# A change to a kernel

A Trainium2 kernel in raw Bass. Each change is traced through the code before it is run; then its result is given, and at the end why.

## The inputs

From the reference program:

~~~python
kernel_name = 'mk_decoder_postln_d1_seqx_r8_27a9ef'
~~~

The reference program's inputs, by name, type and shape:

~~~text
x: float32 [32, 128, 128]
ctx_1024: float32 [32, 128, 128]
L0_attn_W_in: float32 [512, 128]
L0_attn_conv_w: float32 [256, 1, 4]
L0_attn_conv_b: float32 [256]
L0_attn_W_x: float32 [96, 256]
L0_attn_W_dt: float32 [256, 64]
L0_attn_b_dt: float32 [256]
L0_attn_A_log: float32 [256, 16]
L0_attn_D_skip: float32 [256]
L0_attn_W_out: float32 [128, 256]
L0_xattn_W_Q: float32 [128, 128]
L0_xattn_W_K: float32 [128, 128]
L0_xattn_W_V: float32 [128, 128]
L0_xattn_W_O: float32 [128, 128]
L0_ffn_w_red: float32 [128, 16]
L0_ffn_wg: float32 [8, 16]
L0_ffn_w1: float32 [8, 128, 512]
L0_ffn_b1: float32 [8, 512]
L0_ffn_w2: float32 [8, 512, 128]
L0_ffn_b2: float32 [8, 128]
~~~

## The kernel

This version passes the check below. Parts that the changes do not touch are left out, as marked.

~~~python
from contextlib import ExitStack
import numpy as np
import concourse.bass as bass
from concourse import mybir
ALU = mybir.AluOpType
ACT = mybir.ActivationFunctionType
AX = mybir.AxisListType
F32 = mybir.dt.float32
BF16 = mybir.dt.bfloat16
I32 = mybir.dt.int32
U32 = mybir.dt.uint32
P = 128
NSEQ = 32
UB = 4
UN = NSEQ // UB
UT = UB * P
H, DH = 8, 16
EI, NST, RANK = 256, 16, 64
NE, FF = 8, 512
FC = FF // P
TOK = NSEQ * P
CAP = TOK + P
ROW = P + 2
NT = TOK // P + NE - 1
GT = 3
NG = NT // GT
QR = P // UB
EPS = 1e-5
def at_least(eng, sem, n):
    if isinstance(n, int) and n <= 0:
        return
    eng.wait_ge(sem, n)
class Chain:
    def __init__(self, eng, sem):
        self.eng, self.sem, self.done, self.n = eng, sem, 0, 0
    def __call__(self, ins):
        self.n += 1
        ins.then_inc(self.sem, 1)
        self.eng.wait_ge(self.sem, self.done + self.n)
    def enter(self, rounds, per_round):
        self.before, self.per_round = self.done + self.n, per_round
        self.done, self.n = self.before + rounds * per_round, 0
    def leave(self, rounds):
        assert self.n == self.per_round, f"a round has {self.n} steps"
        self.done, self.n = self.before + rounds * self.per_round, 0
def decoder_program(nc, x_t, x_tok, ctx_t, wz_t, wx_t, wdt_t, small, a_log, wout_t, wqkvo_t,
                    wred_t, wg, w1, w2, b12, consts, out):
    ctx = ExitStack()
    with ctx:
        def sb(name, shape, dt=F32):
            return ctx.enter_context(nc.sbuf_tensor(name, shape, dt))
        def sem(name):
            return ctx.enter_context(nc.semaphore(name))
        lists = nc.dram_tensor("expert_lists", [(NE + 1) * CAP, ROW], F32, kind="Internal").ap()
        bias_parts = nc.dram_tensor("bias_parts", [3, NE * (FF + P)], BF16, kind="Internal").ap()
        ps = ctx.enter_context(nc.psum_tensor("ps", [P, 8, 512], F32))
# ... lines 57 to 62 left out
        CW = 2 * P + 8 + 32 + 4 + 39 * 8 + 4
# ... lines 64 to 73 left out
        ones3 = sb("ones3", [P, P], BF16)
        ones_f = sb("ones_f", [P, P])
        mh = sb("mh", [P, 4])
        dbc = sb("dbc", [P, 96]); dlt = sb("dlt", [RANK, 1])
        v = sb("v", [P, 14, 2]); dn = sb("dn", [P, 8, 2 * NST])
        yd = sb("yd", [P, 2, P]); wsum = sb("wsum", [P, 2, P])
        wr = sb("wr", [P, NE]); g8 = sb("g8", [NE, 20]); wgT = sb("wgT", [16, NE])
        xt = sb("xt", [P, 2, UT]); xk = sb("xk", [P, 2, UT]); ct_in = sb("ct_in", [P, 2, UT])
        zs = sb("zs", [P, 2, UT]); sg = sb("sg", [P, 2, UT]); g = sb("g", [P, 2, UT])
        xs = sb("xs", [P, UB, P]); st = sb("st", [P, UB, 6]); mv = sb("mv", [P, 4, UB])
        ve = sb("ve", [P, UB]); rs = sb("rs", [P, UB]); nb = sb("nb", [P, UB])
        xs2 = sb("xs2", [P, UB, P]); st2 = sb("st2", [P, UB, 6]); mv2 = sb("mv2", [P, 4, UB])
        ve2 = sb("ve2", [P, UB]); rs2 = sb("rs2", [P, UB]); nb2 = sb("nb2", [P, UB])
        x1 = sb("x1", [P, UB, P]); x1r = sb("x1r", [P, 2, UB, P]); x1T = sb("x1T", [P, UT])
        qbd = sb("qbd", [P, 2, H, UB, P]); kt = sb("kt", [P, UB, P])
        VW = H * (P + DH)
        vbd = sb("vbd", [P, 2, UB, VW])
        mx = sb("mx", [P, P]); E = sb("E", [P, 4, H, P]); se = sb("se", [P, 2, P])
        pw = E[:, :, :, :].rearrange("p j h q -> p (j h) q")
        re = sb("re", [P, 2, P]); ctT = sb("ctT", [P, UB, P])
        x2 = sb("x2", [P, 2, UB, ROW]); x2T = sb("x2T", [P, UB, P])
        df = sb("df", [P, UB, NE]); er = sb("er", [P, UB, NE]); rk = sb("rk", [P, UB, NE])
        r4 = sb("r4", [P, 6, UB]); oh = sb("oh", [P, UB, NE], BF16)
        seen = sb("seen", [P, 2, NE], BF16); cu = sb("cu", [P, NE]); pr = sb("pr", [P, UB, NE])
        idx = sb("idx", [P, 2, UB], U32)
        pad = sb("pad", [P, ROW]); tailx = sb("tailx", [QR, UB], U32)
        tb = sb("tb", [1, 12, NT]); cn = sb("cn", [P, 8, NE]); cni = sb("cni", [1, NE], I32)
        ge = sb("ge", [1, 2, NT * NE]); tab = sb("tab", [1, 2, NT], I32); pad_at = sb("pad_at", [1, NE], I32)
        BW = NE * (FF + P) // P
        bf = sb("bf", [P, 3, BW]); bp = sb("bp", [P, 3, BW], BF16)
        bias = sb("bias", [P, NE * (FF + P)], BF16)
        NX = 2 * GT
        xr = sb("xr", [P, NX, ROW]); xrT = sb("xrT", [P, GT, P])
        q0 = qbd[:, 0, :, :, :].rearrange("p h b q -> p (h b q)")
        q1 = qbd[:, 1, :, :, :].rearrange("p h b q -> p (h b q)")
        hg = q0[:, 0:GT * FF].rearrange("p (s f) -> p s f", s=GT)
        hT = q0[:, GT * FF:2 * GT * FF].rearrange("p (s f) -> p s f", s=GT)
        rsd = q1[:, 0:NX * P].rearrange("p (s f) -> p s f", s=NX)
        ot = q1[:, NX * P:2 * NX * P].rearrange("p (s f) -> p s f", s=NX)
        tix = sb("tix", [P, NX], U32)
        tnew = sb("tnew", [P, NX], U32)
        st3 = sb("st3", [P, NX, 6]); mv3 = sb("mv3", [P, 4, NX])
        ve3 = sb("ve3", [P, NX]); rs3 = sb("rs3", [P, NX]); nb3 = sb("nb3", [P, NX])
        S = {n: sem(n) for n in (
            "consts_in weights_in experts_in bias_in bias_out bias_back memset_done ones_done mix_rows mix_rows_copied "
            "delta_pre delta_raw exp_a exp_b ln_c dax yd_ready router_norm router_pow wg_turned wgT_ready "
            "router_mm wr_ready "
            "z_ready z_copied z_scaled gate_ready g_ready mixed ln1_var ln1_rstd ln1_shift x1_ready x1_kept x1T_ready "
            "x1T_copied q_ready qbd_ready k_ready k_copied v_ready v_copied "
            "scores  shifted exp_ready recip_ready attn_ready ctx_ready ctx_copied "
            "proj ln2_sum ln2_var ln2_rstd ln2_shift x2_ready x2T_ready x2T_copied logits diff_ready "
            "gate_exp onehot pos_ready idx_ready pads_out pad_ready counts table_ready "
            "dve act pool rowT rowT_copied hidden gelu hidT hidT_copied y_ready res_ready var3 rstd3 "
            "shift3 out_ready").split()}
        xt_in = [sem(f"xt_in{p}") for p in range(2)]
        xk_in = [sem(f"xk_in{p}") for p in range(2)]
        ct_in_s = [sem(f"ctx_in{p}") for p in range(2)]
        rows_out = [sem(f"rows_out{k}") for k in range(2 * UB)]
        rows_in = [sem(f"rows_in{k}") for k in range(NX)]
        final_out = [sem(f"final_out{k}") for k in range(NX)]
        def schedule(eng, unit, chain=None, per_round=0):
            for a in (-2, -1, 0, 1):
                unit(a, a // 2, a % 2, range(a, a + 1))
            with eng.Fori(1, 3) as k:
                if chain:
                    chain.enter(k - 1, per_round)
                unit(2 * k, k, 0, range(2, 5))
                unit(2 * k + 1, k, 1, range(3, 6))
                if chain:
                    chain.leave(2)
            for a in (6, 7, 8, 9):
                unit(a, a // 2, a % 2, range(a, a + 1))
        def runs(which, shift):
            return 0 <= which[0] + shift < UN
        def schedule2(eng, group, chain=None, per_round=0):
            for n in range(5):
                group(n, n // 2, n % 2)
            with eng.Fori(2, NG // 2 - 1) as k:
                if chain:
                    chain.enter(k - 2, per_round)
                group(2 * k + 1, k, 1)
                group(2 * k + 2, k + 1, 0)
                if chain:
                    chain.leave(NG // 2 - 3)
            for n in range(NG - 2, NG + 2):
                group(n, n // 2, n % 2)
        block = ctx.enter_context(nc.Block())
        @block.sync
        def _(sp):
            def load(n, par):
                cols = bass.ds(n * UT, UT)
                at_least(sp, S["z_ready"], n - 1 if not isinstance(n, int) or n > 1 else 0)
                sp.dma_start(xt[:, par, :], x_t[:, cols]).then_inc(xt_in[par], 16)
                at_least(sp, S["ln1_var"], n - 1 if not isinstance(n, int) or n > 1 else 0)
                sp.dma_start(xk[:, par, :], x_tok[:, cols]).then_inc(xk_in[par], 16)
                at_least(sp, S["v_ready"], n - 1 if not isinstance(n, int) or n > 1 else 0)
                sp.dma_start(ct_in[:, par, :], ctx_t[:, cols]).then_inc(ct_in_s[par], 16)
            sp.dma_start(wx[:, :, :], wx_t).then_inc(S["consts_in"], 16)
            sp.dma_start(wdt[:, :], wdt_t).then_inc(S["consts_in"], 16)
            sp.dma_start(sm[:, :], small).then_inc(S["consts_in"], 16)
            sp.dma_start(alog[:, :, :], a_log).then_inc(S["consts_in"], 16)
            sp.dma_start(cst[:, :], consts).then_inc(S["consts_in"], 16)
            sp.dma_start(wz[:, :], wz_t).then_inc(S["weights_in"], 16)
            load(0, 0)
            sp.dma_start(wout[:, :, :], wout_t).then_inc(S["weights_in"], 16)
            sp.dma_start(wqkvo[:, :, :], wqkvo_t).then_inc(S["weights_in"], 16)
            sp.dma_start(wred[:, :], wred_t).then_inc(S["weights_in"], 16)
            sp.dma_start(wgs[:, :], wg).then_inc(S["weights_in"], 16)
            load(1, 1)
            sp.dma_start(bf[:, 0, :], b12).then_inc(S["bias_in"], 16)
            sp.dma_start(w1s[:, :], w1).then_inc(S["experts_in"], 16)
            sp.dma_start(w2s[:, :], w2).then_inc(S["experts_in"], 16)
            sp.wait_ge(S["bias_out"], 1)
            sp.dma_start(bias_parts.rearrange("k (p f) -> p k f", p=P), bp[:, :, :]).then_inc(S["bias_back"], 16)
            sp.wait_ge(S["bias_back"], 16)
            sp.wait_ge(S["memset_done"], 4)
            sp.dma_start(bias[0:3, :], bias_parts).then_inc(S["bias_back"], 16)
            with sp.Fori(1, UN // 2) as k:
                load(2 * k, 0)
                load(2 * k + 1, 1)
            sp.wait_ge(S["pad_ready"], 1)
            sp.wait_ge(S["counts"], 2)
            for e in range(NE // 2):
                at = sp.value_load(pad_at[0:1, e:e + 1], min_val=0, max_val=NE * CAP)
                sp.dma_start(lists[bass.ds(at, P), :], pad[:, :]).then_inc(S["pads_out"], 16)
            sp.wait_ge(S["table_ready"], 1)
            for n, q in enumerate(rows_out):
                sp.wait_ge(q, 16 * (UN // 2 + n // UB))
            sp.wait_ge(S["pads_out"], 16 * NE)
            def group(n, k, par):
                if isinstance(n, int) and n >= NG:
                    return
                for s in range(GT):
                    t = n * GT + s
                    slot = par * GT + s
                    if not (isinstance(n, int) and n < 2):
                        at_least(sp, S["res_ready"], t - NX + 1)
                    at = sp.value_load(tab[0:1, 0, bass.ds(t, 1)], min_val=0, max_val=NE * CAP)
                    sp.dma_start(xr[:, slot, :], lists[bass.ds(at, P), :]).then_inc(rows_in[slot], 16)
            group(0, 0, 0)
            group(1, 0, 1)
            with sp.Fori(1, (NG + 1) // 2 - 1) as k:
                group(2 * k, k, 0)
                group(2 * k + 1, k, 1)
            group(NG - 1, NG // 2, 0)
        @block.tensor
        def _(pe):
            mm, tr = nc.tensor.matmul, nc.tensor.transpose
            pe.wait_ge(S["consts_in"], 80)
            pe.wait_ge(S["ones_done"], 1)
            for c in range(2):
                mm(W0[:, 0:96], ones_f[:, :], wx[:, c, :], start=(c == 0), stop=(c == 1))
            for c in range(2):
                last = mm(W1[0:RANK, 0:1], wx[:, c, 0:RANK], ones_f[:, 0:1], start=(c == 0), stop=(c == 1))
            last.then_inc(S["mix_rows"], 1)
            pe.wait_ge(S["mix_rows_copied"], 1)
            for c in range(2):
                last = mm(W2[:, c:c + 1], wdt[:, c * P:(c + 1) * P], dlt[:, :], start=True, stop=True)
            last.then_inc(S["delta_raw"], 1)
            def router():
                pe.wait_ge(S["router_norm"], 2)
                pe.wait_ge(S["weights_in"], 80)
                tr(CT[0:16, 0:NE], g8[:, 0:16], ident[0:NE, 0:NE]).then_inc(S["wg_turned"], 1)
                pe.wait_ge(S["wgT_ready"], 1)
                mm(CT[:, 16:16 + NE], wred[:, :], wgT[:, :], start=True, stop=True).then_inc(S["router_mm"], 1)
            def unit(a, k, par, which):
                z, m, q, r = a + 2, a + 1, a - 1, a - 2
                gate, mix, att, post, route = (runs(which, x) for x in (2, 1, 0, -1, -2))
                mp = 1 - par
                mixer_out = ps[:, 4 + which[0], :] if which[0] < 0 else W0
                def score(i, first):
                    jj = first % UB
                    pp = par if first < UB else mp
                    if first == UB:
                        pe.wait_ge(S["qbd_ready"], m + 1)
                        pe.wait_ge(S["k_copied"], m + 1)
                    at_least(pe, S["shifted"], i - 1)
                    for hh in range(2):
                        last = mm(ps[:, 2 * (jj % 2) + hh, :], kt[:, jj, :],
                                  qbd[:, pp, 4 * hh:4 * hh + 4, jj, :], start=True, stop=True)
                    last.then_inc(S["scores"], 1)
                def context(j):
                    jj, vp = (j - 2) % UB, par if j >= 2 else mp
                    pe.wait_ge(S["attn_ready"], UB * a + j - 1)
                    if j == 2:
                        pe.wait_ge(S["v_copied"], a + 1)
                        at_least(pe, S["ctx_copied"], a)
                    for h in range(H):
                        last = mm(CT[:, jj * P:(jj + 1) * P], vbd[:, vp, jj, h * P:(h + 1) * P],
                                  E[:, jj, h, :], start=(h == 0), stop=(h == H - 1))
                    last.then_inc(S["ctx_ready"], 1)
                if gate:
                    pe.wait_ge(xt_in[par], (k + 2) * 16)
                    if which[0] > 0:
                        at_least(pe, S["ln1_var"], z)
                    if route:
                        pe.wait_ge(S["x2T_copied"], r + 1)
                    if att:
                        pe.wait_ge(S["k_copied"], a + 1)
                    if which[0] == -2:
                        pe.wait_ge(S["weights_in"], 80)
                    mm(W0, wz[:, 0:P], xt[:, par, :], start=True, stop=True)
                    mm(W1, wz[:, P:2 * P], xt[:, par, :], start=True, stop=True).then_inc(S["z_ready"], 1)
                if which[0] == -2:
                    router()
                if post:
                    context(0)
                if att:
                    if which[0] == 0:
                        pe.wait_ge(S["ln1_var"], 2)
                    score(UB * a + 1, 1)
                if post:
                    context(1)
                if mix:
# ... lines 288 to 294 left out
                    last.then_inc(S["x1T_ready"], 1)
                if post:
                    pe.wait_ge(S["ctx_copied"], q + 1)
                    if route:
# ... lines 299 to 306 left out
                if route:
# ... lines 308 to 310 left out
                    mm(pos, before[:, :], oh[:, :, :], start=True, stop=False, **kw)
                    mm(pos, ones_b[:, :], seen[:, mp, :].unsqueeze(1).to_broadcast([P, UB, NE]),
                       start=False, stop=False, **kw)
                    for t in range(1, UB):
# ... lines 315 to 319 left out
                if mix:
                    pe.wait_ge(S["x1T_copied"], m + 1)
                    if post:
                        pe.wait_ge(S["ln2_sum"], q + 1)
                    elif att:
                        pe.wait_ge(S["qbd_ready"], a + 1)
                    if which[0] == -1:
                        pe.wait_ge(S["router_mm"], 1)
                    mm(W2, wqkvo[:, 0, :], x1T[:, :], start=True, stop=True).then_inc(S["q_ready"], 1)
                if att:
# ... lines 330 to 343 left out
                if mix:
                    if att:
                        pe.wait_ge(S["v_copied"], a + 1)
                    km = k if par == 0 else k + 1
                    pe.wait_ge(ct_in_s[mp], (km + 1) * 16)
                    mm(W1, wqkvo[:, 1, :], ct_in[:, mp, :], start=True, stop=True).then_inc(S["k_ready"], 1)
# ... lines 350 to 355 left out
                if mix:
                    score(UB * a + UB, UB)
                if post:
                    pe.wait_ge(S["x2_ready"], q + 1)
                    if gate:
# ... lines 361 to 363 left out
                    last.then_inc(S["x2T_ready"], 1)
                if post:
                    pe.wait_ge(S["x2T_copied"], q + 1)
                    if mix:
# ... lines 368 to 373 left out
            schedule(pe, unit)
            pe.wait_ge(S["idx_ready"], UN)
            mm(W0[:, 0:NE], ones_b[:, :], seen[:, 1, :], start=True, stop=True).then_inc(S["counts"], 1)
            XT, Y = ps[:, 0, 0:P], ps[:, 7, 0:P]
# ... lines 378 to 380 left out
            def turn_rows(t, k, slot):
                pe.wait_ge(rows_in[slot], 16 * (k + 1))
                at_least(pe, S["rowT_copied"], t)
                tr(XT, xr[:, slot, 0:P], ident).then_inc(S["rowT"], 1)
            experts = {}
            turn_rows(0, 0, 0)
            def group(n, k, par):
                whole = isinstance(n, int)
                if whole and n == NG - 2 or not whole and par == 1:
                    experts.clear()
                for s in range(GT):
                    t = n * GT + s
                    if not whole or t < NT:
                        e = pe.value_load(tab[0:1, 1, bass.ds(t, 1)], min_val=0, max_val=NE - 1)
                        experts[s] = e
                        if not whole or t >= GT:
                            at_least(pe, S["gelu"], t - GT + 1)
                        mm(ps[:, 1 + s, :], ones3[:, :], bias[:, bass.ds(e * FF, FF)], start=True, stop=False)
                        pe.wait_ge(S["rowT_copied"], t + 1)
                        mm(ps[:, 1 + s, :], xrT[:, s, :], w1s[:, bass.ds(e * FF, FF)],
                           start=False, stop=True).then_inc(S["hidden"], 1)
                    if not whole or t + 1 < NT:
                        if s < 2:
                            turn_rows(t + 1, k, par * GT + s + 1)
                        else:
                            turn_rows(t + 1, k if par == 0 else k + 1, (1 - par) * GT)
                    if not whole or (1 <= t < NT + 1):
                        sb_ = (s - 1) % GT
                        pe.wait_ge(S["gelu"], t)
                        if not whole or t - 1 >= GT:
                            at_least(pe, S["hidT_copied"], t - GT)
                        for c in range(FC):
                            last = tr(ps[:, 4 + sb_, c * P:(c + 1) * P], hg[:, sb_, c * P:(c + 1) * P], ident)
                        last.then_inc(S["hidT"], 1)
                    if not whole or (2 <= t < NT + 2):
                        sc = (s - 2) % GT
                        if sc not in experts:
                            experts[sc] = pe.value_load(tab[0:1, 1, bass.ds(t - 2, 1)], min_val=0, max_val=NE - 1)
                        e = experts[sc]
                        if not whole or t > 2:
                            at_least(pe, S["res_ready"], t - 2)
                        mm(Y, ones3[:, :], bias[:, bass.ds(e * P + NE * FF, P)], start=True, stop=False)
                        pe.wait_ge(S["hidT_copied"], t - 1)
                        for c in range(FC):
                            last = mm(Y, hT[:, sc, c * P:(c + 1) * P], w2s[:, bass.ds(e * FF + c * P, P)],
                                      start=False, stop=(c == FC - 1))
                        last.then_inc(S["y_ready"], 1)
            schedule2(pe, group)
        @block.scalar
        def _(act):
            A = nc.scalar.activation
# ... lines 432 to 439 left out
            A(dn[:, 3, :], dn[:, 2, :], ACT.Exp).then_inc(S["exp_a"], 1)
            def unit(a, k, par, which):
                z, m, q, r = a + 2, a + 1, a - 1, a - 2
                gate, mix, att, post, route = (runs(which, x) for x in (2, 1, 0, -1, -2))
                mp = 1 - par
                def exps(j):
                    i = UB * a + j
                    act.wait_ge(S["shifted"], i + 1)
                    A(E[:, j, :, :], E[:, j, :, :], ACT.Exp).then_inc(S["exp_ready"], 1)
                def heads(h0, h1):
                    for h in range(h0, h1):
                        last = A(qbd[:, mp, h, :, :], W2, ACT.Identity, scale=hmask[:, h:h + 1])
                    return last
                def gate_parts():
                    act.wait_ge(S["z_ready"], z + 1)
                    at_least(act, S["g_ready"], z)
                    if which[0] < 0:
                        A(sg[:, :, :], ps[:, 4:6, :], ACT.Tanh, scale=0.5).then_inc(S["gate_ready"], 1)
                        return
                    A(zs[:, :, :], ps[:, 4:6, :], ACT.Identity)
                    A(sg[:, :, :], ps[:, 4:6, :], ACT.Tanh, scale=0.5).then_inc(S["z_copied"], 1)
                    act.wait_ge(S["z_copied"], z + 1)
                    A(sg[:, :, :], sg[:, :, :], ACT.Identity, bias=ones_c).then_inc(S["gate_ready"], 1)
                if gate and which[0] < 0:
                    gate_parts()
                if mix:
# ... lines 466 to 470 left out
                    last.then_inc(S["x1_ready"], 1)
                if gate and which[0] >= 0:
                    gate_parts()
                if att:
                    exps(0)
                if post:
                    act.wait_ge(S["ctx_ready"], UB * a)
                    at_least(act, S["proj"], q)
                    A(ctT[:, :, :], CT, ACT.Identity).then_inc(S["ctx_copied"], 1)
# ... lines 480 to 488 left out
                if att:
                    act.wait_ge(S["v_ready"], a + 1)
                    at_least(act, S["ctx_ready"], UB * (a - 1))
                    A(vbd[:, par, :, :].rearrange("p b (h w) -> p b h w", w=P + DH)[:, :, :, 0:DH],
                      W1, ACT.Identity).then_inc(S["v_copied"], 1)
                if mix:
                    act.wait_ge(S["q_ready"], m + 1)
                    at_least(act, S["scores"], UB * (m - 1) if not isinstance(m, int) or m > 1 else 0)
                    heads(0, H).then_inc(S["qbd_ready"], 1)
                    act.wait_ge(S["k_ready"], m + 1)
                    at_least(act, S["scores"], UB * m)
                    A(kt[:, :, :], W1, ACT.Identity).then_inc(S["k_copied"], 1)
                if att:
                    exps(2)
                if post:
                    act.wait_ge(S["ln2_shift"], q + 1)
                    if not isinstance(q, int) or q >= 2:
                        for t in range(UB):
                            act.wait_ge(rows_out[mp * UB + t], 16 * k)
# ... lines 508 to 510 left out
                    last.then_inc(S["x2_ready"], 1)
                if post:
                    act.wait_ge(S["x2T_ready"], q + 1)
                    at_least(act, S["logits"], q)
# ... lines 515 to 519 left out
            for e in range(NE // 2, NE):
                at = act.value_load(pad_at[0:1, e:e + 1], min_val=0, max_val=NE * CAP)
                act.dma_start(lists[bass.ds(at, P), :], pad[:, :]).then_inc(S["pads_out"], 16)
            def copy_rows(t, s):
                act.wait_ge(S["rowT"], t + 1)
                if not isinstance(t, int) or t >= GT:
                    at_least(act, S["hidden"], t - GT + 1)
                A(xrT[:, s, :], ps[:, 0, 0:P], ACT.Identity).then_inc(S["rowT_copied"], 1)
            copy_rows(0, 0)
            def group(n, k, par):
                whole = isinstance(n, int)
                for s in range(GT):
                    t = n * GT + s
                    if not whole or t < NT:
                        act.wait_ge(S["hidden"], t + 1)
                        if not whole or t >= GT:
                            at_least(act, S["hidT"], t - GT + 1)
                        A(hg[:, s, :], ps[:, 1 + s, :], ACT.Gelu).then_inc(S["gelu"], 1)
                    if not whole or t + 1 < NT:
                        copy_rows(t + 1, (s + 1) % GT)
                    if s < 2 and (not whole or 2 <= n):
                        act.wait_ge(S["shift3"], n - 1)
                        for slot in range(par * GT + s, par * GT + 2 * s + 1):
                            if not whole or n >= 4:
                                act.wait_ge(final_out[slot], 16 * (k - 1))
                            A(ot[:, slot, :], rsd[:, slot, :], ACT.Identity, bias=nb3[:, slot:slot + 1],
                              scale=rs3[:, slot:slot + 1]).then_inc(S["out_ready"], 1)
            schedule2(act, group)
        @block.vector
        def _(dve):
            V = nc.vector
# ... lines 551 to 585 left out
            link(V.scalar_tensor_tensor(v[:, 13, :], v[:, 0, :], 0.0, v[:, 12, :], ALU.max, ALU.add))
            delta = v[:, 13, :].unsqueeze(2).to_broadcast([P, 2, NST])
            dve.wait_ge(S["act"], 1)
            dn3 = dn[:, :, :].rearrange("p k (c n) -> p k c n", c=2)
# ... lines 590 to 592 left out
            pw3 = pw[:, :, :].rearrange("p (c n) t -> p c n t", c=2)
            link(V.tensor_tensor(pw3[:, :, :, 0], dn[:, 4, 0:NST].unsqueeze(1).to_broadcast([P, 2, NST]), delta, ALU.mult))
            dve.wait_ge(S["exp_a"], 2)
            w, src = 1, 3
            while w < P:
                link(V.tensor_tensor(pw[:, :, w:2 * w], pw[:, :, 0:w],
                                     dn[:, src, :].unsqueeze(2).to_broadcast([P, 2 * NST, w]), ALU.mult))
                nxt = 8 - src if src != 3 else 5
                nxt = {3: 5, 5: 6, 6: 5}[src]
                if 2 * w < P:
# ... lines 603 to 611 left out
            def router():
# ... lines 613 to 617 left out
                V.tensor_copy(wgT[:, :], CT[0:16, 0:NE]).then_inc(S["wgT_ready"], 1)
                dve.wait_ge(S["router_mm"], 1)
                link(V.tensor_copy(wr[:, :], CT[:, 16:16 + NE]))
                dve.wait_ge(S["bias_in"], 16)
# ... lines 622 to 626 left out
            def variance(st, mv, ve, done):
                V.tensor_tensor(mv[:, 0], st[:, :, 1], st[:, :, 4], ALU.add)
                V.tensor_tensor(mv[:, 1], st[:, :, 1], st[:, :, 4], ALU.subtract)
                link(V.scalar_tensor_tensor(mv[:, 2], st[:, :, 2], P * EPS, st[:, :, 5], ALU.add, ALU.add))
                link(V.scalar_tensor_tensor(mv[:, 3], mv[:, 1], 0.25, mv[:, 1], ALU.mult, ALU.mult))
                V.scalar_tensor_tensor(ve, mv[:, 2], 1.0 / P, mv[:, 3], ALU.mult, ALU.add).then_inc(done, 1)
            def layer_norm(xs, st, mv, ve, done):
                for b in range(UB):
                    last = V.bn_stats(st[:, b, :], xs[:, b, :])
                link(last)
                variance(st, mv, ve[:, :], done)
            def unit(a, k, par, which):
                z, m, q, r = a + 2, a + 1, a - 1, a - 2
                gate, mix, att, post, route = (runs(which, x) for x in (2, 1, 0, -1, -2))
                mp = 1 - par
                mixer_out = ps[:, 4 + which[0], :] if which[0] < 0 else W0
                lg = W2[:, 0:UB * NE].rearrange("p (t e) -> p t e", t=UB)
                pos = CT[:, 0:UB * NE].rearrange("p (t e) -> p t e", t=UB)
                def maximum(j):
                    i = UB * a + j
                    dve.wait_ge(S["scores"], i + 1)
                    pp = 2 * (j % 2)
                    link(V.tensor_reduce(mx[:, :], ps[:, pp:pp + 2, :].rearrange("p g (h q) -> p q (g h)", h=4),
                                         AX.X, ALU.max))
                def shift(j):
                    i = UB * a + j
                    pp = 2 * (j % 2)
                    at_least(dve, S["ctx_ready"], i - 3)
                    V.tensor_tensor(E[:, j, :, :], ps[:, pp:pp + 2, :].rearrange("p g (h q) -> p (g h) q", h=4),
                                    mx[:, :].unsqueeze(1).to_broadcast([P, H, P]),
                                    ALU.subtract).then_inc(S["shifted"], 1)
                def inverse(j):
                    i = UB * a + j
                    jj, pp = (j - 1) % UB, (j - 1) % 2
                    dve.wait_ge(S["exp_ready"], i)
                    at_least(dve, S["attn_ready"], i - 2)
                    link(V.tensor_reduce(se[:, pp, :], E[:, jj, :, :].rearrange("p h q -> p q h"), AX.X, ALU.add))
                    V.reciprocal(re[:, pp, :], se[:, pp, :]).then_inc(S["recip_ready"], 1)
                if route:
                    dve.wait_ge(S["logits"], r + 1)
                    link(V.tensor_reduce(r4[:, 0, :], lg, AX.X, ALU.max))
                    V.tensor_tensor(df[:, :, :], lg, r4[:, 0, :].unsqueeze(2).to_broadcast([P, UB, NE]),
                                    ALU.subtract).then_inc(S["diff_ready"], 1)
                    dve.wait_ge(S["diff_ready"], r + 1)
                    link(V.scalar_tensor_tensor(rk[:, :, :].rearrange("p t e -> p (t e)"),
                                                df[:, :, :].rearrange("p t e -> p (t e)"), 0.0, rank,
                                                ALU.is_ge, ALU.mult))
                    link(V.tensor_reduce(r4[:, 1, :], rk[:, :, :], AX.X, ALU.max))
                    link(V.tensor_tensor(oh[:, :, :], rank.rearrange("p (t e) -> p t e", t=UB),
                                         r4[:, 1, :].unsqueeze(2).to_broadcast([P, UB, NE]), ALU.is_equal))
                    V.tensor_reduce(cu[:, :], oh[:, :, :].rearrange("p t e -> p e t"), AX.X,
                                    ALU.add).then_inc(S["onehot"], 1)
                if post:
                    inverse(0)
                if att:
                    maximum(0)
                    shift(0)
                if which[0] < 0 and gate:
                    dve.wait_ge(S["gate_ready"], z + 1)
                    V.scalar_tensor_tensor(zs[:, :, :], sg[:, :, :], 1.0, ps[:, 4:6, :], ALU.add,
                                           ALU.mult).then_inc(S["z_copied"], 1)
                if which[0] == -2:
                    router()
                if att:
                    inverse(1)
                    maximum(1)
                    shift(1)
                if post:
                    dve.wait_ge(S["proj"], q + 1)
                    at_least(dve, S["x2_ready"], q)
                    dve.wait_ge(S["x1_kept"], q + 1)
                    V.tensor_tensor(xs2[:, :, :], W2.rearrange("p (b d) -> p b d", b=UB),
                                    x1r[:, mp, :, :], ALU.add).then_inc(S["ln2_sum"], 1)
                    dve.wait_ge(S["ln2_sum"], q + 1)
                    layer_norm(xs2, st2, mv2, ve2, S["ln2_var"])
                if route:
                    at_least(dve, S["onehot"], r + 1)
                    V.tensor_tensor(seen[:, par, :], seen[:, mp, :], cu[:, :], ALU.add)
                    dve.wait_ge(S["pos_ready"], r + 1)
                    link(V.tensor_tensor(pr[:, :, :], pos, oh[:, :, :], ALU.mult))
                    link(V.tensor_reduce(r4[:, 2, :], pr[:, :, :], AX.X, ALU.add))
                    link(V.scalar_tensor_tensor(r4[:, 3, :], r4[:, 1, :], float(-CAP), r4[:, 2, :],
                                                ALU.mult, ALU.add))
                    dve.wait_ge(S["gate_exp"], r + 1)
                    link(V.tensor_reduce(r4[:, 4, :], er[:, :, :], AX.X, ALU.add))
                    V.reciprocal(x2[:, par, :, P], r4[:, 4, :])
                    link(V.tensor_scalar(x2[:, par, :, P + 1], x2[:, par, :, P + 1], float(2 * UT), None, ALU.add))
                    V.tensor_scalar(idx[:, par, :], r4[:, 3, :], float(NE * CAP), None,
                                    ALU.add).then_inc(S["idx_ready"], 1)
                if att:
                    inverse(2)
                if post:
                    dve.wait_ge(S["ln2_rstd"], q + 1)
                    V.scalar_tensor_tensor(nb2[:, :], mv2[:, 0], -0.5, rs2[:, :], ALU.mult,
                                           ALU.mult).then_inc(S["ln2_shift"], 1)
                if att:
                    maximum(2)
                    shift(2)
                if gate:
                    dve.wait_ge(S["mixed"], z + 1)
                    dve.wait_ge(xk_in[par], 16 * (k + 2))
# ... lines 728 to 745 left out
            link(V.tensor_copy(cn[:, 0, :], W0[:, 0:NE]))
            link(V.tensor_scalar(cn[0:1, 1, :], rank[0:1, 0:NE], float(-CAP), float(NE * CAP), ALU.mult, ALU.add))
            V.tensor_tensor(pad_at[:, :], cn[0:1, 1, :], cn[0:1, 0, :], ALU.add).then_inc(S["counts"], 1)
            link(V.tensor_scalar(cn[0:1, 3, :], cn[0:1, 0, :], float(P - 1), 1.0 / P, ALU.add, ALU.mult))
# ... lines 750 to 753 left out
            link(V.tensor_tensor(g3[:, 0], tnum.rearrange("p (t e) -> p t e", e=NE),
                                 cn[0:1, 5, :].unsqueeze(1).to_broadcast([1, NT, NE]), ALU.is_ge))
            link(V.tensor_reduce(tb[:, 0, :], g3[:, 0], AX.X, ALU.add))
            link(V.tensor_tensor(g3[:, 1], g3[:, 0],
                                 cn[0:1, 4, :].unsqueeze(1).to_broadcast([1, NT, NE]), ALU.mult))
            link(V.tensor_reduce(tb[:, 1, :], g3[:, 1], AX.X, ALU.add))
            link(V.tensor_tensor(tb[:, 2, :], tnum.rearrange("p (t e) -> p t e", e=NE)[:, :, 0], tb[:, 1, :], ALU.subtract))
            link(V.tensor_scalar(tb[:, 3, :], tb[:, 0, :], float(CAP), None, ALU.mult))
            link(V.scalar_tensor_tensor(tb[:, 4, :], tb[:, 2, :], float(P), tb[:, 3, :], ALU.mult, ALU.add))
            link(V.tensor_scalar(tab[:, 0, :], tb[:, 4, :], float(NE * CAP), None, ALU.min))
            V.tensor_scalar(tab[:, 1, :], tb[:, 0, :], float(NE - 1), None, ALU.min).then_inc(S["table_ready"], 1)
            def group(n, k, par):
                whole = isinstance(n, int)
                for s in range(GT):
                    t = n * GT + s
                    if s == 0 and (not whole or n >= 2):
                        dve.wait_ge(S["rstd3"], n - 1)
                        lo, hi = par * GT, par * GT + GT
                        V.scalar_tensor_tensor(nb3[:, lo:hi], mv3[:, 0, lo:hi], -0.5, rs3[:, lo:hi],
                                               ALU.mult, ALU.mult).then_inc(S["shift3"], 1)
                    if not whole or 1 <= t < NT + 1:
                        sb_ = (s - 1) % GT
                        dve.wait_ge(S["hidT"], t)
                        if not whole or t - 1 >= GT:
                            at_least(dve, S["y_ready"], t - GT)
                        V.tensor_copy(hT[:, sb_, :], ps[:, 4 + sb_, :]).then_inc(S["hidT_copied"], 1)
                    if not whole or 2 <= t < NT + 2:
                        slot = (par * GT + s - 2) % NX
                        dve.wait_ge(S["y_ready"], t - 1)
                        if not whole or t - 2 >= NX:
                            at_least(dve, S["out_ready"], t - 2 - NX + 1)
                        V.tensor_copy(tnew[:, slot:slot + 1], xr[:, slot, P + 1:ROW])
                        V.scalar_tensor_tensor(rsd[:, slot, :], ps[:, 7, 0:P], xr[:, slot, P:P + 1],
                                               xr[:, slot, 0:P], ALU.mult, ALU.add).then_inc(S["res_ready"], 1)
                        dve.wait_ge(S["res_ready"], t - 1)
                        link(V.bn_stats(st3[:, slot, :], rsd[:, slot, :]))
                    if s == 1 and (not whole or 1 <= n <= NG):
                        lo = (1 - par) * GT
                        variance(st3[:, lo:lo + GT, :], mv3[:, :, lo:lo + GT], ve3[:, lo:lo + GT], S["var3"])
                        if not whole or n >= 3:
                            for slot in range(lo, lo + GT):
                                dve.wait_ge(final_out[slot], 16 * (k if par == 1 else k - 1))
                        link(V.tensor_copy(tix[:, lo:lo + GT], tnew[:, lo:lo + GT]))
            schedule2(dve, group, link, VECTOR_STEPS_2)
        @block.gpsimd
        def _(pool):
            G = nc.gpsimd
            G.memset(ones3[:, :], 0.0).then_inc(S["memset_done"], 1)
            pool.wait_ge(S["memset_done"], 1)
            G.memset(ones3[0:3, :], 1.0).then_inc(S["memset_done"], 1)
            G.iota(tailx[:, :], pattern=[[QR, UB]], base=NE * CAP, channel_multiplier=1).then_inc(S["memset_done"], 1)
            G.memset(bias[:, :], 0.0).then_inc(S["memset_done"], 1)
            G.memset(vbd[:, 0, :, :], 0.0)
            pool.wait_ge(S["router_norm"], 1)
            G.tensor_tensor(g8[:, 17:18], g8[:, 16:17], g8[:, 19:20], ALU.pow).then_inc(S["router_pow"], 1)
            G.memset(vbd[:, 1, :, :], 0.0).then_inc(S["memset_done"], 1)
            pool.wait_ge(S["pad_ready"], 1)
            pool.wait_ge(S["memset_done"], 5)
            for t in range(UB):
                G.indirect_dma_start(out=lists, out_offset=bass.IndirectOffsetOnAxis(ap=tailx[:, t:t + 1], axis=0),
                                     in_=pad[0:QR, :], in_offset=None).then_inc(rows_out[UB + t], 16)
            def unit(a, k, par, which):
                z, m, q, r = a + 2, a + 1, a - 1, a - 2
                gate, mix, att, post, route = (runs(which, x) for x in (2, 1, 0, -1, -2))
                mp = 1 - par
                def normalize(j):
                    i = UB * a + j
                    jj, pp = (j - 1) % UB, (j - 1) % 2
                    pool.wait_ge(S["recip_ready"], i)
                    G.tensor_tensor(E[:, jj, :, :], E[:, jj, :, :],
                                    re[:, pp, :].unsqueeze(1).to_broadcast([P, H, P]),
                                    ALU.mult).then_inc(S["attn_ready"], 1)
                def scatter(first, count):
                    if route:
                        for t in range(first, first + count):
                            G.indirect_dma_start(
                                out=lists, out_offset=bass.IndirectOffsetOnAxis(ap=idx[:, par, t:t + 1], axis=0),
                                in_=x2[:, par, t, :], in_offset=None).then_inc(rows_out[par * UB + t], 16)
                if post:
                    normalize(0)
                if gate:
                    pool.wait_ge(S["z_copied"], z + 1)
                    if which[0] == -2:
                        pool.wait_ge(S["yd_ready"], 1)
                    scaled = g if which[0] < 0 else zs
                    if which[0] < 0:
                        at_least(pool, S["mixed"], z)
                    for c in range(2):
                        last = G.tensor_tensor(scaled[:, c, :].rearrange("p (b l) -> p b l", b=UB),
                                               zs[:, c, :].rearrange("p (b l) -> p b l", b=UB),
                                               yd[:, c, :].unsqueeze(1).to_broadcast([P, UB, P]), ALU.mult)
                    if which[0] < 0:
                        last.then_inc(S["g_ready"], 1)
                    else:
                        last.then_inc(S["z_scaled"], 1)
                        pool.wait_ge(S["z_scaled"], z - 1)
                        pool.wait_ge(S["gate_ready"], z + 1)
                        at_least(pool, S["mixed"], z)
                        G.tensor_tensor(g[:, :, :], zs[:, :, :], sg[:, :, :], ALU.mult).then_inc(S["g_ready"], 1)
                if att:
                    normalize(1)
                if post:
                    pool.wait_ge(S["ln2_var"], q + 1)
                    at_least(pool, S["x2_ready"], q)
                    if route and att:
                        pool.wait_ge(S["idx_ready"], r + 1)
                    G.tensor_tensor(rs2[:, :], ve2[:, :], mh[:, :], ALU.pow).then_inc(S["ln2_rstd"], 1)
                if att:
                    normalize(2)
                if route and not att:
                    pool.wait_ge(S["idx_ready"], r + 1)
                scatter(0, 2)
                if gate:
                    pool.wait_ge(S["ln1_var"], z + 1)
                    at_least(pool, S["x1_ready"], z)
                    G.tensor_tensor(rs[:, :], ve[:, :], mh[:, :], ALU.pow).then_inc(S["ln1_rstd"], 1)
                if att:
                    normalize(3)
                scatter(2, 2)
            schedule(pool, unit)
            def group(n, k, par):
                whole = isinstance(n, int)
                def power():
                    if not whole or 1 <= n <= NG:
                        lo = (1 - par) * GT
                        pool.wait_ge(S["var3"], n)
                        if not whole:
                            pool.wait_ge(S["out_ready"], (n - 1) * GT)
                        G.tensor_tensor(rs3[:, lo:lo + GT], ve3[:, lo:lo + GT], mh[:, 0:GT],
                                        ALU.pow).then_inc(S["rstd3"], 1)
                if not whole or n < NG:
                    power()
                if not whole or 2 <= n:
                    if whole:
                        pool.wait_ge(S["out_ready"], (n - 1) * GT)
                    for s in range(GT):
                        slot = par * GT + s
                        G.indirect_dma_start(
                            out=out, out_offset=bass.IndirectOffsetOnAxis(ap=tix[:, slot:slot + 1], axis=0),
                            in_=ot[:, slot, :], in_offset=None, bounds_check=TOK - 1,
                            oob_is_err=False).then_inc(final_out[slot], 16)
                if whole and n >= NG:
                    power()
            schedule2(pool, group)
            for slot in range(NX):
                pool.wait_ge(final_out[slot], 16 * ((NG + (slot < GT)) // 2))
            for n, q in enumerate(rows_out):
                pool.wait_ge(q, 16 * (UN // 2 + n // UB))
            pool.wait_ge(S["pads_out"], 16 * NE)
            pool.wait_ge(S["bias_back"], 32)
VECTOR_STEPS = 48
VECTOR_STEPS_2 = 12
def constants():
    f = np.float32
    p = np.arange(P)
    hmask = (p[:, None] // DH == np.arange(H)[None, :]).astype(f) * f(DH ** -0.5)
    rank = np.tile(NE - np.arange(NE), UB)[None, :].repeat(P, 0).astype(f)
    ids = (p[:, None] + P * np.arange(UB)[None, :] - 2 * UT).astype(f)
    tnum = np.repeat(np.arange(NT), NE)[None, :].repeat(P, 0).astype(f)
    before = (p[:, None] < p[None, :]).astype(f)
    rest = np.zeros((P, 4), f)
    rest[:, 0], rest[:, 1] = 1.0, -0.5
    return np.ascontiguousarray(np.concatenate(
        [np.eye(P, dtype=f), before, hmask, rank, ids, tnum, rest], 1))
def kernel(x, ctx_1024, L0_attn_W_in, L0_attn_conv_w, L0_attn_conv_b, L0_attn_W_x, L0_attn_W_dt,
# ... lines 919 to 922 left out
    def c(a):
        return np.ascontiguousarray(a)
# ... lines 925 to 948 left out
    args = [nc.dram_tensor("in_" + n, a.shape, mybir.dt.from_np(a.dtype), kind="ExternalInput").ap()
            for n, a in ins.items()]
    out = nc.dram_tensor("out", [TOK, P], F32, kind="ExternalOutput").ap()
# ... lines 952 to 955 left out
~~~

## The check

Each version is built for the chip and then run in the instruction-level simulator with its race detector on. The run must end, and the outputs must be finite and agree with the reference within bounds. A version can fail by a data race, a semaphore race, a deadlock, NaN or inf, wrong values, a read of memory that it has not written, or a refusal by the build. The simulator fills memory that was never written with NaN and refuses most reads of bytes that still belong to an earlier tile. The race detector takes semaphore waits and drains, with what follows from them, as order. Queue order serves between TensorE's matmuls and transposes, except in the row-tile case below; on another engine it does not order a compute instruction's write after an earlier compute instruction's read, whatever the distance. It also counts as data races, when nothing orders them, two engines on one PSUM bank and 32-partition quadrant, reads included; two matmuls from different row tiles of one tiling mode into one bank and quadrant; and two Pool instructions in which different Q7 cores both read or both write the same 16 partitions, the cores being counted from each operand's start partition. A wait on an engine's compute instruction covers its earlier compute instructions. Most reads of SBUF or PSUM bytes last written under another tensor's name are refused, padding included.

## Change 1, to the kernel above

~~~diff
--- before.py
+++ after.py
@@ -197,6 +197,7 @@
                 at = sp.value_load(pad_at[0:1, e:e + 1], min_val=0, max_val=NE * CAP)
                 sp.dma_start(lists[bass.ds(at, P), :], pad[:, :]).then_inc(S["pads_out"], 16)
             sp.wait_ge(S["table_ready"], 1)
+            first = sp.value_load(tab[0:1, 0, 0:1], min_val=0, max_val=NE * CAP)
             for n, q in enumerate(rows_out):
                 sp.wait_ge(q, 16 * (UN // 2 + n // UB))
             sp.wait_ge(S["pads_out"], 16 * NE)
@@ -208,7 +209,10 @@
                     slot = par * GT + s
                     if not (isinstance(n, int) and n < 2):
                         at_least(sp, S["res_ready"], t - NX + 1)
-                    at = sp.value_load(tab[0:1, 0, bass.ds(t, 1)], min_val=0, max_val=NE * CAP)
+                    if isinstance(t, int) and t == 0:
+                        at = first
+                    else:
+                        at = sp.value_load(tab[0:1, 0, bass.ds(t, 1)], min_val=0, max_val=NE * CAP)
                     sp.dma_start(xr[:, slot, :], lists[bass.ds(at, P), :]).then_inc(rows_in[slot], 16)
             group(0, 0, 0)
             group(1, 0, 1)
@@ -678,6 +682,12 @@
                                     ALU.add).then_inc(S["onehot"], 1)
                 if post:
                     inverse(0)
+                if which[0] == UN:
+                    jj = UB - 1
+                    dve.wait_ge(S["recip_ready"], UB * UN)
+                    V.tensor_tensor(E[:, jj, :, :], E[:, jj, :, :],
+                                    re[:, jj % 2, :].unsqueeze(1).to_broadcast([P, H, P]),
+                                    ALU.mult).then_inc(S["attn_ready"], 1)
                 if att:
                     maximum(0)
                     shift(0)
@@ -829,7 +839,7 @@
                             G.indirect_dma_start(
                                 out=lists, out_offset=bass.IndirectOffsetOnAxis(ap=idx[:, par, t:t + 1], axis=0),
                                 in_=x2[:, par, t, :], in_offset=None).then_inc(rows_out[par * UB + t], 16)
-                if post:
+                if post and which[0] < UN:
                     normalize(0)
                 if gate:
                     pool.wait_ge(S["z_copied"], z + 1)
~~~

### Trace

1. Hunks, in order.
 - Sync, before the `rows_out` waits: `first = sp.value_load(tab[0:1, 0, 0:1], ...)`, a new register read of `tab` row 0, element 0.
 - Sync `group`: at `t == 0` with a Python int, `at = first`; otherwise the old load. It touches `lists`, `xr` slot 0 and `rows_in[0]`.
 - Vector `unit`: when `which[0] == UN` (8), after `inverse(0)`, a wait on `recip_ready`, then a multiply of `E[:, 3]` by `re[:, 1]` in place, incrementing `attn_ready`.
 - Pool `unit`: `normalize(0)` is skipped when `which[0]` is 8, and with it the wait on `recip_ready` 32, the write of `E[:, 3]` and one `attn_ready` increment.

2. Sync load. Who writes `tab` row 0 before `first` is read? Vector writes `tab[:, 0, :]` through `link(...)`, then writes `tab[:, 1, :]` with `.then_inc(S["table_ready"], 1)`. Sync has passed `sp.wait_ge(S["table_ready"], 1)` just above the new line, so the value is final. The `rows_out` and `pads_out` waits protect `lists`, not `tab`, and they still stand before the first `dma_start` from `lists`. The move is ordered.

3. Sync `group`. For `group(0, 0, 0)`, n is 0, so s = 0 gives t = 0, `at = first`, slot 0. For s = 1, 2 t is 1, 2 and the load is made. In the `Fori`, n is `2 * k`, not an int, so t is not an int and the load is made. The last call has n = NG - 1. NT = 32 + 7 = 39, NG = 13, so n = 12 and t = 36 to 38. Only tile 0 uses `first`, with the same bounds. Nothing changes in value.

4. Which trips reach the Vector hunk? `schedule` calls a = -2 to 1, then the loop with `which` range(2, 5) and range(3, 6), then a = 6 to 9. `which[0]` is 8 only at a = 8. The loop body does not contain the instruction and it does not use `link`, so the `VECTOR_STEPS` count of 48 per round is untouched. On Pool, a = 8 has post = runs(8, -1), 7, true, and the new condition is false there. At a = 9 post is false anyway. Exactly one normalization moves.

5. Indices. Pool's `normalize(0)` at a = 8 has i = 32, jj = (0 - 1) % 4 = 3, pp = (-1) % 2 = 1, wait `recip_ready` 32. The Vector form uses jj = 3, `re[:, 1]`, wait 32. Same data, same shape [P, 8, 128]. All operands are fp32 SBUF with the same start partition, so the Vector instruction is legal, and the in-place operand is index for index.

6. Neighbours on Vector. `inverse(0)` at a = 8 waits `exp_ready` 32 and `attn_ready` 30, reduces `E[:, 3]` under `link` into `se[:, 1]`, then `V.reciprocal(re[:, 1, :], ...)` increments `recip_ready` to 32. The new wait for 32 orders both `re` and the earlier read of `E[:, 3]`. The Trainium skill warns that a following Vector instruction may read stale results without a semaphore; here the semaphore is present. The Exp write to `E[:, 3]` is covered by `exp_ready` 32. Local data is sound.

7. Increments of `attn_ready`. Pool now gives 31: normalize(1), (2), (3) at a = 0; normalize(0) to (3) at a = 1 to 7. That is 3 + 28 = 31. Vector gives the 32nd. The total stays 32, so no waiter starves. Are the two engines' increments ordered?

8. The 31st Pool increment is `normalize(3)` at a = 7: i = 31, jj = 2, waits `recip_ready` 31, multiplies `E[:, 2]` by `re[:, 0]`. The Vector multiply waits only on `attn_ready` 30 (from `at_least(dve, S["attn_ready"], i - 2)` with i = 32). The value 30 means `normalize(2)` of a = 7 is done, not `normalize(3)`.

9. Could another chain put Pool's `normalize(3)` before the Vector multiply?
 - `exp_ready` 32 comes from `exps(3)`, which waits `shifted` 32; that is Vector's own shift, whose wait is `ctx_ready` 28.
 - `logits` 7 at a = 8 (r = 6) rests on x2 for q = 6, hence `ln2_shift` 7, hence Pool's `ln2_rstd` 7 in unit 7. That power stands before `normalize(2)` and `normalize(3)` in Pool's code.
 - PE's context waits are `UB * a + j - 1`: at a = 7, j = 2 and 3, 29 and 30. The wait for 31 is `context(0)` of unit 8.
 - Scalar's `rows_out` waits in unit 7 (q = 6, mp = 0, k = 3) need 48 on the par 0 queues, met by scatters at a = 2, 4, 6, all before unit 7.
 - `gate_exp` 7, and anything through `idx_ready`, lies after the new instruction in Vector's unit 8.
 Vector lines 728 to 745, the tail of the unit, are partly left out, as are parts of PE and Scalar. For j = 3 the printed `inverse` asks only for 31 - 2 = 29. No printed line supplies the order.

10. Consequence at PE. `context(0)` in unit 8: jj = (0 - 2) % 4 = 2, `pe.wait_ge(S["attn_ready"], 31)`, then reads `E[:, 2, h, :]`. With Pool still inside `normalize(3)` the semaphore is 30. Vector's multiply may finish and raise it to 31. The wait is then met by the wrong increment, and PE may read `E[:, 2]` while Pool is writing it. If Pool finishes first, the wait is met by the right one. So one wait, value 31, can be met by two different, unordered increments.

11. Before the change both increments came from Pool. There, the last multiply followed `normalize(3)` in Pool's own queue and completion of the later covered the earlier. Removing it from Pool removed that order. The `recip_ready` 32 wait went with it on Pool; its next work in unit 8 is `ln2_var` 8, which comes through `proj` of q = 7 and hence through contexts, so nothing else there needs it.

12. `context(1)` in unit 8 waits 32 and reads `E[:, 3]`. Value 32 needs all 31 Pool increments and Vector's one, so both writers are then done. That wait is sound; only the wait for 31 is ambiguous. Deadlock does not follow: Vector's multiply needs `recip_ready` 32, its own earlier work, and `attn_ready` 30 from Pool.

13. Weighing. The Sync hunks are harmless, and the moved multiply has the right values and operands. The fault is the shared counter: Pool's 31st and Vector's increment are unordered, and PE's wait for 31 accepts either. That ambiguity exists on every schedule. The data race on `E[:, 2]` is only its consequence on schedules where Vector finishes first. The forecast is a semaphore race on `attn_ready`; what could save it is an unprinted wait in Vector's unit tail.

Verdict before the run: it fails with a semaphore race (chance of passing: 10 in 100).

### Result

The version failed with a semaphore race.

~~~text
SemaphoreRace: DVE (I-4674) increments semaphore 146:attn_ready from 31 to 32 and is not ordered after PE (I-1118)'s wait for it >= 31, which can be met by Pool (I-5447) (incremented it to 31) and also by this update: on hardware the wait may pass after either.
~~~

## Trying a fix

Steps 8 to 10 found this fault. DVE I-4674 is the moved multiply, Pool I-5447 is `normalize(3)` at a = 7, and PE I-1118 waits for `attn_ready` 31 in `context(0)`. The repair tried here orders Vector's increment behind Pool's 31st.

~~~diff
--- before.py
+++ after.py
@@ -686,4 +686,5 @@
                     jj = UB - 1
                     dve.wait_ge(S["recip_ready"], UB * UN)
+                    dve.wait_ge(S["attn_ready"], UB * UN - 1)
                     V.tensor_tensor(E[:, jj, :, :], E[:, jj, :, :],
                                     re[:, jj % 2, :].unsqueeze(1).to_broadcast([P, H, P]),
~~~

Waiting for 31 places Vector's increment after all 31 Pool increments, the ones that PE's wait counts, so it is safe without following that wait. The total stays 32. The new risk is a deadlock, but Pool's `normalize(3)` at a = 7 needs `recip_ready` 31 and earlier work, nothing from Vector's unit 8. The wait is no `link` step and lies outside the loop. A remaining risk is a second fault among the left-out lines. Chance of passing: 92 in 100.

The patched version passed the check.

The run confirms that the wait for `attn_ready` 31 removes the reported race and brings no deadlock; the patched version was not run on a chip. The patch cures the fault and keeps the moved multiply on Vector. It gives up that multiply's freedom to run before Pool's `normalize(3)` of unit 7. That Vector makes `recip_ready` 31 before unit 8 rests on an `inverse(3)` in left-out lines. The Sync hunks were not tested alone.

## Why change 1 failed

For a wait for at least a count, an increment that it does not count is safe when it is ordered after the wait, or after the increments that the wait counted. Vector's was ordered after neither. Before the change both came from Pool, whose `normalize(0)` in unit 8 followed `normalize(3)`.

A chip could be harmed (not run): the two scatters before Pool's `normalize(3)` in unit 7 can delay it, and PE would then read `E[:, 2]` unscaled or half scaled. A fast enough Pool hides the fault.

The trace in hindsight. The forecast before the first run was right, and steps 7 to 10 decided it. The result settles the doubt left open in steps 9 and 13, which rested on left-out parts of Vector's unit tail, PE and Scalar: nothing there orders Vector's increment after PE's wait or after Pool's 31st increment. The data race on `E[:, 2]` named in step 10 is a consequence of the same fault, and the message does not report it. The patched version removes it too, since 31 is then reached only when Pool's `normalize(3)` is done. Steps 2 and 3, which close the Sync load, agree with the patched version, which keeps those lines.

To carry over. When the last increment of a counting semaphore moves to another engine, check every wait for at least a lower value: the moved increment is safe for them when it is ordered after those waits or after the increments that they count; an unchanged total is not enough.
